# Attention pipeline rescheduled: projection, V, row-maximum and normalisation steps moved, unit numbering derived from the schedule, split waits moved into the max tiles

A Trainium2 kernel in raw Bass, reviewed for correctness before it was run.

## The reference

~~~python
import numpy as np
import jax
import jax.numpy as jnp
def _softmax(x, axis=-1):
    return jax.nn.softmax(x, axis=axis)
def _gelu(x):
    return jax.nn.gelu(x, approximate=True)
def _silu(x):
    return jax.nn.silu(x)
def _sigmoid(x):
    return jax.nn.sigmoid(x)
def _layernorm(x, axis=-1, eps=1e-05):
    m = jnp.mean(x, axis=axis, keepdims=True)
    v = jnp.var(x, axis=axis, keepdims=True)
    return (x - m) / jnp.sqrt(v + eps)
def _scatter_add(tgt, idx, src, axis=0):
    return tgt.at[idx].add(src)
def _segment_sum(src, seg, n):
    return jax.ops.segment_sum(src, seg, n)
kernel_name = 'mk_macaron_d1_jaxref_r8_30e8dd'
def setup_inputs(seed: int=0):
    np.random.seed(seed)
    _w = jnp.asarray
    def _L0_attn_setup():
        import jax, jax.numpy as jnp
        import numpy as np
        B, T, D = (4, 256, 128)
        NUM_HEADS, HEAD_DIM = (16, 64)
        ROPE_THETA = 10000.0
        def precompute_freqs_cis(dim, max_seq_len, theta=10000.0):
            inv_freq = 1.0 / theta ** (jnp.arange(0, dim, 2, dtype=jnp.float32) / dim)
            freqs = jnp.outer(jnp.arange(max_seq_len, dtype=jnp.float32), inv_freq)
            return (jnp.cos(freqs), jnp.sin(freqs))
        def apply_rotary_emb(x, cos, sin):
            c = cos[None, None, :, :]
            s = sin[None, None, :, :]
            x1, x2 = jnp.split(x.astype(jnp.float32), 2, axis=-1)
            return jnp.concatenate([x1 * c - x2 * s, x1 * s + x2 * c], axis=-1).astype(x.dtype)
        key = jax.random.key(seed)
        ks = jax.random.split(key, 5)
        scale = 1.0 / np.sqrt(D)
        return {'x': jax.random.normal(ks[0], (B, T, D), dtype=jnp.float32), 'wq': jax.random.normal(ks[1], (NUM_HEADS * HEAD_DIM, D), dtype=jnp.float32) * scale, 'wk': jax.random.normal(ks[2], (NUM_HEADS * HEAD_DIM, D), dtype=jnp.float32) * scale, 'wv': jax.random.normal(ks[3], (NUM_HEADS * HEAD_DIM, D), dtype=jnp.float32) * scale, 'wo': jax.random.normal(ks[4], (D, NUM_HEADS * HEAD_DIM), dtype=jnp.float32) * scale}
    _L0_attn_in = _L0_attn_setup()
    def _L0_ffn_setup():
        import jax, jax.numpy as jnp
        import numpy as np
        DIM = 128
        HIDDEN = 384
        SCALE = 1.0 / 127.0
        def _dequant(w_int, dtype):
            return w_int.astype(dtype) * jnp.asarray(SCALE, dtype)
        key = jax.random.key(seed)
        k_x, k_g, k_u, k_d = jax.random.split(key, 4)
        x = jax.random.normal(k_x, (4, 256, DIM), dtype=jnp.float32)
        w_gate = jax.random.randint(k_g, (HIDDEN, DIM), -127, 128, dtype=jnp.int32)
        w_up = jax.random.randint(k_u, (HIDDEN, DIM), -127, 128, dtype=jnp.int32)
        w_down = jax.random.randint(k_d, (DIM, HIDDEN), -127, 128, dtype=jnp.int32)
        return {'x': x, 'w_gate': w_gate, 'w_up': w_up, 'w_down': w_down}
    _L0_ffn_in = _L0_ffn_setup()
    _d = {'L0_attn_x': _L0_attn_in['x'], 'L0_attn_wq': _L0_attn_in['wq'], 'L0_attn_wk': _L0_attn_in['wk'], 'L0_attn_wv': _L0_attn_in['wv'], 'L0_attn_wo': _L0_attn_in['wo'], 'L0_ffn_w_gate': _L0_ffn_in['w_gate'], 'L0_ffn_w_up': _L0_ffn_in['w_up'], 'L0_ffn_w_down': _L0_ffn_in['w_down']}
    _x0 = _d['L0_attn_x']
    _d['L0_attn_x'] = jax.random.normal(jax.random.fold_in(jax.random.key(seed), 1), (4, 1024, 128), dtype=_x0.dtype)
    del _x0
    return _d
def reference(L0_attn_x, L0_attn_wq, L0_attn_wk, L0_attn_wv, L0_attn_wo, L0_ffn_w_gate, L0_ffn_w_up, L0_ffn_w_down):
    def _L0_attn_ref(x, wq, wk, wv, wo):
        import jax, jax.numpy as jnp
        import numpy as np
        B, T, D = (4, 256, 128)
        NUM_HEADS, HEAD_DIM = (16, 64)
        ROPE_THETA = 10000.0
        def precompute_freqs_cis(dim, max_seq_len, theta=10000.0):
            inv_freq = 1.0 / theta ** (jnp.arange(0, dim, 2, dtype=jnp.float32) / dim)
            freqs = jnp.outer(jnp.arange(max_seq_len, dtype=jnp.float32), inv_freq)
            return (jnp.cos(freqs), jnp.sin(freqs))
        def apply_rotary_emb(x, cos, sin):
            c = cos[None, None, :, :]
            s = sin[None, None, :, :]
            x1, x2 = jnp.split(x.astype(jnp.float32), 2, axis=-1)
            return jnp.concatenate([x1 * c - x2 * s, x1 * s + x2 * c], axis=-1).astype(x.dtype)
        batch, seq_len, _ = x.shape
        q = jnp.einsum('btd,od->bto', x, wq, preferred_element_type=jnp.float32)
        k = jnp.einsum('btd,od->bto', x, wk, preferred_element_type=jnp.float32)
        v = jnp.einsum('btd,od->bto', x, wv, preferred_element_type=jnp.float32)
        q = q.reshape(batch, seq_len, NUM_HEADS, HEAD_DIM).transpose(0, 2, 1, 3)
        k = k.reshape(batch, seq_len, NUM_HEADS, HEAD_DIM).transpose(0, 2, 1, 3)
        v = v.reshape(batch, seq_len, NUM_HEADS, HEAD_DIM).transpose(0, 2, 1, 3)
        cos, sin = precompute_freqs_cis(HEAD_DIM, seq_len, ROPE_THETA)
        q = apply_rotary_emb(q, cos, sin)
        k = apply_rotary_emb(k, cos, sin)
        scale = jnp.asarray(HEAD_DIM ** (-0.5), dtype=jnp.float32)
        scores = jnp.einsum('bhid,bhjd->bhij', q, k, preferred_element_type=jnp.float32) * scale
        causal = jnp.tril(jnp.ones((seq_len, seq_len), dtype=bool))
        scores = jnp.where(causal, scores, -jnp.inf)
        probs = jax.nn.softmax(scores, axis=-1).astype(x.dtype)
        out = jnp.einsum('bhij,bhjd->bhid', probs, v, preferred_element_type=jnp.float32).astype(x.dtype)
        out = out.transpose(0, 2, 1, 3).reshape(batch, seq_len, NUM_HEADS * HEAD_DIM)
        out = jnp.einsum('btd,od->bto', out, wo, preferred_element_type=jnp.float32)
        return out
    def _L0_ffn_ref(x, w_gate, w_up, w_down):
        import jax, jax.numpy as jnp
        import numpy as np
        DIM = 128
        HIDDEN = 384
        SCALE = 1.0 / 127.0
        def _dequant(w_int, dtype):
            return w_int.astype(dtype) * jnp.asarray(SCALE, dtype)
        wg = _dequant(w_gate, x.dtype)
        wu = _dequant(w_up, x.dtype)
        wd = _dequant(w_down, x.dtype)
        gate = jnp.einsum('bsd,hd->bsh', x, wg)
        up = jnp.einsum('bsd,hd->bsh', x, wu)
        h = jax.nn.silu(gate) * up
        return jnp.einsum('bsh,dh->bsd', h, wd)
    x = L0_attn_x
    x = x + 0.5 * _L0_ffn_ref(_layernorm(x, axis=-1), L0_ffn_w_gate, L0_ffn_w_up, L0_ffn_w_down)
    x = x + _L0_attn_ref(_layernorm(x, axis=-1), L0_attn_wq, L0_attn_wk, L0_attn_wv, L0_attn_wo)
    x = x + 0.5 * _L0_ffn_ref(_layernorm(x, axis=-1), L0_ffn_w_gate, L0_ffn_w_up, L0_ffn_w_down)
    return x
_drawn_inputs = setup_inputs
def setup_inputs(seed=0):
    import zlib
    import numpy as np
    out = dict(_drawn_inputs(seed))
    spreads = {}
    factors = {'L0_attn_wq': 8.0, 'L0_attn_wk': 8.0, 'L0_attn_wv': 8.0, 'L0_attn_wo': 8.0}
    for name, (base, spread) in spreads.items():
        noise = np.random.default_rng([zlib.crc32(name.encode()), seed]).standard_normal(out[name].shape)
        drawn = base * np.exp(spread * noise) if base else spread * noise
        out[name] = jnp.asarray(drawn.astype(out[name].dtype))
    for name, factor in factors.items():
        out[name] = (out[name] * factor).astype(out[name].dtype)
    return out
~~~

## The kernel before

This version passed the check below.

Parts that the change does not touch are left out, as marked.

~~~python
import concourse.bass as bass
from concourse import mybir
from contextlib import ExitStack
F32 = mybir.dt.float32
F32R = mybir.dt.float32r
BF16 = mybir.dt.bfloat16
INT32 = mybir.dt.int32
ACT = mybir.ActivationFunctionType
ALU = mybir.AluOpType
AX = mybir.AxisListType
BATCH, SEQ, DIM = 4, 1024, 128
HEADS, HEAD_DIM, HIDDEN = 16, 64, 384
TOKENS = BATCH * SEQ
ROPE_THETA = 10000.0
EPS = 1e-5
DEQUANT = 1.0 / 127.0
SCORE_SCALE = HEAD_DIM ** -0.5
P = 128
CHUNK = 512
N_CHUNKS = TOKENS // CHUNK
FF_TILES = HIDDEN // P
PAIRS = HEADS // 2
ALL_PAIRS = BATCH * PAIRS
BLOCKS = SEQ // P
HALF = HEAD_DIM // 2
MASKED = -1e30
EXP_AND_LN = "natural_log_exp_and_others"
def some(count):
    return not isinstance(count, int) or count > 0
def settle(engine):
    engine.nop(nofuse=True)
# ... lines 32 to 36 left out
def macaron_half(nc, tag, x, x_arrived, x_rest_arrived, weights, mean_of, eps_col, mem_a, mem_b, banks, xn_out, x_out, stored, prefetch):
    (gate_high, gate_low), (up_high, up_low), w_down = weights
    with ExitStack() as ctx:
        def sem(name):
            return ctx.enter_context(nc.semaphore(f"{tag}_{name}"))
        def sb(name, shape, dt=F32):
            return ctx.enter_context(nc.sbuf_tensor(f"{tag}_{name}", shape, dt))
# ... lines 44 to 59 left out
        K = FF_TILES
        PAIRS_OF_CHUNKS = N_CHUNKS // 2
        def cols(c):
            return bass.ds(c * CHUNK, CHUNK)
        def all_chunks(engine, chunk):
            for u in range(2):
# ... lines 66 to 71 left out
        with nc.Block() as block:
            @block.tensor
            def _(pe):
# ... lines 75 to 92 left out
                def product(out, high, low, u, k):
                    w = slice(k * P, (k + 1) * P)
                    nc.tensor.matmul(out, high[:, w], xn_high[u][:], start=True, stop=False)
                    nc.tensor.matmul(out, high[:, w], xn_low[u][:], start=False, stop=False)
                    return nc.tensor.matmul(out, low[:, w], xn_high[u][:], start=False, stop=True)
                def chunk(i, u, first, last):
                    c = 2 * i + u
# ... lines 100 to 131 left out
                    if norm_b and not (first and u == 0):
                        mean_b(c - 1, N_CHUNKS if last else c + 3)
                    down_of(2)
                if x_arrived is not None:
# ... lines 136 to 266 left out
            def _(sp):
                def body(i):
                    for u in range(2):
                        c = 2 * i + u
                        if norm_b:
                            sp.wait_ge(xn_b_done, c + 1)
                            sp.dma_start(xn_out[:, cols(c)], xn_b[u]).then_inc(stored[u], 16)
                        else:
                            sp.wait_ge(x_done, c + 1)
                            sp.dma_start(x_out[:, cols(c)], x[:, cols(c)]).then_inc(stored[u], 16)
                body(0)
                if prefetch is not None:
                    xn_cur, w_cur, w_pairs, loaded = prefetch
                    for u in range(2):
                        sp.wait_ge(stored[u], 16)
                    sp.dma_start(xn_cur[:, 0, :], xn_out[:, 0:SEQ]).then_inc(loaded[0], 16)
                    sp.dma_start(w_cur[:, 0, :], w_pairs[0]).then_inc(loaded[0], 16)
                with sp.Fori(1, PAIRS_OF_CHUNKS) as i:
                    body(i)
                if x_out is not None:
                    for u in range(2):
                        sp.wait_ge(stored[u], 16 * PAIRS_OF_CHUNKS)
def attention(nc, x, xn_dram, xn_stored, w_pairs, wo_pairs, xn_cur, w_cur, loaded, cos, sin, tables_arrived, constants,
              probs_mem, v_stage, banks):
    ones64, tri_mask, ident, ident16, mask16 = constants
    ctx = ExitStack()
    with ctx:
        def sb(name, shape, dt=F32):
            return ctx.enter_context(nc.sbuf_tensor(name, shape, dt))
        def sem(name):
            return ctx.enter_context(nc.semaphore(name))
        wo_cur = sb("wo_cur", [P, 2, DIM])
        high = [[sb(f"high_{t}{u}", [P, SEQ], F32R) for t in "qk"] for u in range(2)]
        low = [[sb(f"low_{t}{u}", [P, SEQ], F32R) for t in "qk"] for u in range(2)]
        k_hh = [[sb(f"k_hh{u}{h}", [P, SEQ], F32R) for h in range(2)] for u in range(2)]
        q_hl = [[sb(f"q_hl{u}{h}", [P, SEQ], F32R) for h in range(2)] for u in range(2)]
        k_l1 = [[sb(f"k_l1{u}{h}", [HEAD_DIM + 1, SEQ], F32R) for h in range(2)] for u in range(2)]
        q_hm = [[sb(f"q_hm{u}{h}", [HEAD_DIM + 1, SEQ], F32R) for h in range(2)] for u in range(2)]
        v_cur = sb("v_cur", [P, 2, BLOCKS, P])
        swapped = sb("swapped", [P, CHUNK])
        t_cos = sb("t_cos", [P, CHUNK])
        t_sin = sb("t_sin", [P, CHUNK])
        rotated = sb("rotated", [P, CHUNK])
        max_scratch = sb("max_scratch", [P, CHUNK])
        max_left = sb("max_left", [P, 2 * BLOCKS])
        max_all = sb("max_all", [P, 2 * BLOCKS])
        neg_max_rows = sb("neg_max_rows", [2 * BLOCKS, P], F32R)
        psum_p = [[sb(f"psum_p{c}{h}", [P, CHUNK]) for h in range(2)] for c in range(2)]
        ln_sum = sb("ln_sum", [P, CHUNK])
        inv_sum = sb("inv_sum", [P, 2, CHUNK])
        head_out = sb("head_out", [P, 2, CHUNK])
        probs = probs_mem[:].rearrange("p (s h c) -> p s h c", s=4, h=2)
        scores, out_bank = banks[0:2], banks[2:4]
        max_bank, proj_bank, norm_bank = banks[4:6], banks[6], banks[7]
        ahead_banks = banks[0:4]
        swapped_of, rotated_of = (swapped, inv_sum[:, 0, :]), (rotated, inv_sum[:, 1, :])
        t_cos_of, t_sin_of = (t_cos, head_out[:, 0, :]), (t_sin, head_out[:, 1, :])
        ones_done = sem("ones_done")
        wo_loaded = [sem(f"wo_loaded{u}") for u in range(2)]
        filled = [sem(f"filled{u}") for u in range(2)]
        v_copied = [sem(f"v_copied{u}") for u in range(2)]
        proj_full, proj_free = sem("proj_full"), sem("proj_free")
        swap_done, rope_done, add_done = sem("swap_done"), sem("rope_done"), sem("add_done")
        high_done, split_done = sem("high_done"), sem("split_done")
        max_full, max_free = sem("max_full"), sem("max_free")
        max_ready = sem("max_ready")
        scores_full, probs_done = sem("scores_full"), sem("probs_done")
        out_step, sum_step = sem("out_step"), sem("sum_step")
        norm_full, norm_free = sem("norm_full"), sem("norm_free")
        ln_sum_done, inv_done, head_done = sem("ln_sum_done"), sem("inv_done"), sem("head_done")
        STEPS = [(0, j) for j in (0, 1, 3, 2)] + [(1, j) for j in (0, 1, 7, 2, 6, 3, 5, 4)]
        LAST = [3, 11]
        NS = len(STEPS)
        DIAG = [s for s, (c, j) in enumerate(STEPS) if j >= 4 * c]
        SUMS = [s for s, (c, j) in enumerate(STEPS) if (c, j) != (1, 0)]
        MAX_TILES = [(h, i, c) for h in range(2) for i in range(BLOCKS) for c in range(i // 4 + 1)]
        NT = len(MAX_TILES) + 1
        TILES_OF_STEP = [3,3,3,3,3,3,3,3,0,0,0,0]
        FIRST_TILE = [sum(TILES_OF_STEP[:s]) for s in range(len(STEPS))]
        LAG = 2
        SLOTS = 4
        N_FILL = 16 * 14
        def first_col(s):
            c, j = STEPS[s]
            return max(0, P * (j - 4 * c))
        def proj_unit(p2, u, n):
            return 12 * p2 + 8 * u + n + 1
        def v_unit(quad, n):
            return 12 * quad + 4 + n + 1
        def sums_through(p, s):
            return len(SUMS) * p + len([t for t in SUMS if t <= s])
        def sums_before(p, s, back):
            return sums_through(p, s - back) if s >= back else sums_through(p - 1, s - back + NS)
        PROJ_AT = {1: 0, 3: 1, 5: 2, 7: 3}
        ROPE_AT = {s + 1: n for s, n in PROJ_AT.items()}
        SPLIT_AT = {s + 2: n for s, n in PROJ_AT.items()}
        ROWS_AT = 9
        V_AT = {(0, 9): 0, (0, 10): 1, (0, 11): 2, (1, 0): 3}
        block = ctx.enter_context(nc.Block())
        @block.tensor
        def _(pe):
            def project(p2, u, n, ahead=False):
                t, c = divmod(n, 2)
                if n == 0:
                    pe.wait_ge(loaded[u], 32 * (p2 + 1))
                freed = proj_unit(p2, u, 0 if ahead else n) - 1
                if some(freed):
                    pe.wait_ge(proj_free, freed)
                nc.tensor.matmul((ahead_banks[n] if ahead else proj_bank)[:], w_cur[:, u, t * P:(t + 1) * P], xn_cur[:, u, c * CHUNK:(c + 1) * CHUNK],
                                 start=True, stop=True).then_inc(proj_full, 1)
            def project_v(quad, n):
                if some(v_unit(quad, n) - 1):
                    pe.wait_ge(proj_free, v_unit(quad, n) - 1)
                for b in range(2):
                    last = nc.tensor.matmul(proj_bank[:, 256 * b:256 * (b + 1)],
                                            xn_cur[:, 0, (2 * n + b) * P:(2 * n + b + 1) * P], w_cur[:, 0, 256:512],
                                            start=True, stop=True)
                last.then_inc(proj_full, 1)
            def max_tile(p, u, k):
                h, i, c = MAX_TILES[k]
                w = CHUNK if c < i // 4 else P * (i % 4 + 1)
                if some(NT * p + k - 1 + (k == 0)):
                    pe.wait_ge(max_free, NT * p + k - 1 + (k == 0))
                rows = slice(HEAD_DIM * h, HEAD_DIM * (h + 1))
                nc.tensor.matmul(max_bank[k % 2][:, 0:w], high[u][0][rows, i * P:(i + 1) * P],
                                 high[u][1][rows, c * CHUNK:c * CHUNK + w], start=True, stop=True).then_inc(max_full, 1)
            def max_to_rows(p):
                pe.wait_ge(max_ready, p + 1)
                pe.wait_ge(max_free, NT * p + NT - 2)
                nc.tensor.matmul(max_bank[0][0:2 * BLOCKS, 0:P], max_all[:], ident[:], start=True, stop=True).then_inc(max_full, 1)
            def score(p, u, s, h):
                c, j = STEPS[s]
                x0 = first_col(s)
                q = slice(c * CHUNK + x0, (c + 1) * CHUNK)
                if some(2 * NS * p + 2 * s + h - 1):
                    pe.wait_ge(probs_done, 2 * NS * p + 2 * s + h - 1)
                nc.tensor.matmul(scores[h][:, x0:], k_hh[u][h][:, j * P:(j + 1) * P], q_hl[u][h][:, q], start=True, stop=False)
                if s in DIAG:
                    nc.tensor.matmul(scores[h][:, x0:x0 + P], ident16[:], mask16[:], start=False, stop=False)
                nc.tensor.matmul(scores[h][:, x0:], k_l1[u][h][:, j * P:(j + 1) * P], q_hm[u][h][:, q], start=False,
                                 stop=True).then_inc(scores_full, 1)
            def times_v(p, u, s):
                c, j = STEPS[s]
                x0 = first_col(s)
                if j == 0:
                    if some(2 * (p - 1) + c + 1):
                        pe.wait_ge(head_done, 2 * (p - 1) + c + 1)
                pe.wait_ge(probs_done, 2 * NS * p + 2 * s + 2)
                for h in range(2):
                    last = nc.tensor.matmul(out_bank[c][HEAD_DIM * h:HEAD_DIM * (h + 1), x0:],
                                            v_cur[:, u, j, HEAD_DIM * h:HEAD_DIM * (h + 1)], probs[:, s % SLOTS, h, x0:],
                                            start=(j == 0), stop=(s == LAST[c]))
                last.then_inc(out_step, 1)
            def sum_probs(p, c):
                pe.wait_ge(sum_step, sums_through(p, LAST[c]))
                if some(4 * p + 2 * c):
                    pe.wait_ge(norm_free, 4 * p + 2 * c)
                for h in range(2):
                    last = nc.tensor.matmul(norm_bank[HEAD_DIM * h:HEAD_DIM * (h + 1), :], ones64[:], psum_p[c][h][:],
                                            start=True, stop=True)
                last.then_inc(norm_full, 1)
            def project_out(p, i, u, c):
                if c == 0:
                    pe.wait_ge(wo_loaded[u], 16 * (i + 1))
                pe.wait_ge(head_done, 2 * p + c + 1)
                pe.wait_ge(norm_free, 4 * p + 2 * c + 1)
                nc.tensor.matmul(norm_bank[:], wo_cur[:, u, :], head_out[:, c, :], start=True, stop=True).then_inc(norm_full, 1)
            def pair(i, u, first, last):
                p = 2 * i + u
                has_prev, has_next, has_next2 = not (first and u == 0), not (last and u == 1), not last
                for s in range(NS):
                    if s == 0:
                        if first:
                            pe.wait_ge(ones_done, 4)
                        pe.wait_ge(filled[u], N_FILL * (i + 1))
                        pe.wait_ge(v_copied[u], 16 * (i + 1))
                    if s == 0 and has_next:
                        pe.wait_ge(split_done, 4 * (p + 2))
                    tiles = [FIRST_TILE[s] + k for k in range(TILES_OF_STEP[s]) if has_next]
                    for h in range(2):
                        score(p, u, s, h)
                        if tiles:
                            max_tile(p + 1, 1 - u, tiles.pop(0))
                    if s >= LAG:
                        times_v(p, u, s - LAG)
                    elif has_prev:
                        times_v(p - 1, 1 - u, s - LAG + NS)
                    for k in tiles:
                        max_tile(p + 1, 1 - u, k)
                    if s in PROJ_AT and has_next2:
                        project(i + 1, u, PROJ_AT[s])
                    if s == 2 and has_prev:
                        sum_probs(p - 1, 1)
                    if s == 4 and has_prev:
                        project_out(p - 1, i - 1 + u, 1 - u, 1)
                    if s == 6:
                        sum_probs(p, 0)
                    if s == 8:
                        project_out(p, i, u, 0)
                    if (u, s) in V_AT and has_next2:
                        project_v(i + 1, V_AT[u, s])
                    if s == ROWS_AT and has_next:
                        max_to_rows(p + 1)
            for n in range(4):
                project(0, 0, n, ahead=True)
            pe.wait_ge(split_done, 4)
            for k in range(NT - 1):
                max_tile(0, 0, k)
                if k % 3 == 1 and k < 12:
                    project_v(0, k // 3)
                elif k % 3 == 1:
                    project(0, 1, k // 3 - 4, ahead=True)
            max_to_rows(0)
            for u in range(2):
                pair(0, u, True, False)
            with pe.Fori(1, ALL_PAIRS // 2 - 1) as i:
                for u in range(2):
                    pair(i, u, False, False)
            for u in range(2):
                pair(ALL_PAIRS // 2 - 1, u, False, True)
            for s in range(NS - LAG, NS):
                times_v(ALL_PAIRS - 1, 1, s)
            sum_probs(ALL_PAIRS - 1, 1)
            project_out(ALL_PAIRS - 1, ALL_PAIRS // 2 - 1, 1, 1)
        @block.scalar
        def _(act):
            def swap(p2, u, n, ahead=False):
                act.wait_ge(proj_full, proj_unit(p2, u, n))
                used = 4 * (2 * p2 + u) + n - ahead
                if some(used):
                    act.wait_ge(rope_done, used)
                bank = ahead_banks[n] if ahead else proj_bank
                for g in range(4):
                    src = slice(HALF * (g ^ 1), HALF * (g ^ 1) + HALF)
                    last = nc.scalar.activation(swapped_of[ahead and n % 2][HALF * g:HALF * (g + 1), :], bank[src, :], ACT.Copy)
                last.then_inc(swap_done, 1)
            def keep_v(quad, n, copied0, copied1):
                act.wait_ge(proj_full, v_unit(quad, n))
                if n == 0:
                    if some(copied0):
                        act.wait_ge(v_copied[0], copied0)
                    if some(copied1):
                        act.wait_ge(v_copied[1], copied1)
                nc.scalar.activation(v_stage[:, 2 * n:2 * n + 2, :], proj_bank[:].rearrange("p (b d) -> p b d", b=2),
                                     ACT.Copy).then_inc(proj_free, 1)
            def exponentials(p, s, h):
                x0 = first_col(s)
                act.wait_ge(scores_full, 2 * NS * p + 2 * s + h + 1)
                if h == 0:
                    if some(NS * p + s - SLOTS + 1):
                        act.wait_ge(out_step, NS * p + s - SLOTS + 1)
                    if some(sums_before(p, s, SLOTS - 1)):
                        act.wait_ge(sum_step, sums_before(p, s, SLOTS - 1))
                nc.scalar.activation(probs[:, s % SLOTS, h, x0:], scores[h][:, x0:], ACT.Exp,
                                     scale=SCORE_SCALE).then_inc(probs_done, 1)
            def invert(p, c):
                act.wait_ge(norm_full, 4 * p + 2 * c + 1)
                if some(2 * p + c):
                    act.wait_ge(inv_done, 2 * p + c)
                nc.scalar.activation(ln_sum[:], norm_bank[:], ACT.Ln).then_inc(norm_free, 1)
                act.wait_ge(norm_free, 4 * p + 2 * c + 1)
                if some(2 * (p - 1) + c + 1):
                    act.wait_ge(head_done, 2 * (p - 1) + c + 1)
                nc.scalar.activation(inv_sum[:, c, :], ln_sum[:], ACT.Exp, scale=-1.0).then_inc(inv_done, 1)
            def pair(i, u, first, last):
                p = 2 * i + u
                has_prev, has_next2 = not (first and u == 0), not last
                for s in range(NS):
                    for h in range(2):
                        exponentials(p, s, h)
                    if s in PROJ_AT and has_next2:
                        swap(i + 1, u, PROJ_AT[s])
                    if s == 2 and has_prev:
                        invert(p - 1, 1)
                    if s == 6:
                        invert(p, 0)
                    if (u, s) in V_AT and has_next2:
                        keep_v(i + 1, V_AT[u, s], 16 * (i + 1), 16 * (i + 1))
            act.preload_act_table_set(EXP_AND_LN)
            for n in range(4):
                swap(0, 0, n, ahead=True)
            for n in range(4):
                keep_v(0, n, 0, 0)
            for n in range(4):
                swap(0, 1, n, ahead=True)
            for u in range(2):
                pair(0, u, True, False)
            with act.Fori(1, ALL_PAIRS // 2 - 1) as i:
                for u in range(2):
                    pair(i, u, False, False)
            for u in range(2):
                pair(ALL_PAIRS // 2 - 1, u, False, True)
            invert(ALL_PAIRS - 1, 1)
        @block.vector
        def _(dve):
            def rope_cos(p2, u, n, ahead=False):
                c, b = n % 2, ahead and n % 2
                m = 4 * (2 * p2 + u) + n
                dve.wait_ge(swap_done, m + 1)
                if some(m - ahead):
                    dve.wait_ge(add_done, m - ahead)
                bank = ahead_banks[n] if ahead else proj_bank
                nc.vector.tensor_tensor(t_cos_of[b][:], bank[:], cos[:, c * CHUNK:(c + 1) * CHUNK], ALU.mult).then_inc(proj_free, 1)
            def rope_sin(p2, u, n, ahead=False):
                c, b = n % 2, ahead and n % 2
                nc.vector.tensor_tensor(t_sin_of[b][:], swapped_of[b][:], sin[:, c * CHUNK:(c + 1) * CHUNK],
                                        ALU.mult).then_inc(rope_done, 1)
            def split_high(p2, u, n, ahead=False):
                t, c = divmod(n, 2)
                m = 4 * (2 * p2 + u) + n
                cols = slice(c * CHUNK, (c + 1) * CHUNK)
                if n == 0:
                    if some(N_FILL * p2):
                        dve.wait_ge(filled[u], N_FILL * p2)
                dve.wait_ge(add_done, m + 1)
                nc.vector.tensor_copy(high[u][t][:, cols], rotated_of[ahead and n % 2][:]).then_inc(high_done, 1)
            def split_low(p2, u, n, ahead=False):
                t, c = divmod(n, 2)
                m = 4 * (2 * p2 + u) + n
                cols = slice(c * CHUNK, (c + 1) * CHUNK)
                dve.wait_ge(high_done, m + 1)
                nc.vector.tensor_tensor(low[u][t][:, cols], rotated_of[ahead and n % 2][:],
                                        high[u][t][:, cols].bitcast(F32), ALU.subtract).then_inc(split_done, 1)
            def max_of(p, k):
                h, i, c = MAX_TILES[k]
                dve.wait_ge(max_full, NT * p + k + 1)
                col = slice(BLOCKS * h + i, BLOCKS * h + i + 1)
                if c < i // 4:
                    nc.vector.reduce_max(max_left[:, col], max_bank[k % 2][:], AX.X).then_inc(max_free, 1)
                else:
                    w = P * (i % 4 + 1)
                    if k:
                        dve.wait_ge(max_free, NT * p + k)
                    settle(dve)
                    nc.vector.tensor_tensor_reduce(out=max_scratch[:, 0:w], in0=max_bank[k % 2][:, 0:w],
                                                   in1=tri_mask[:, CHUNK - w:], scale=1.0, scalar=-3e38, op0=ALU.add,
                                                   op1=ALU.max, accum_out=max_all[:, col]).then_inc(max_free, 1)
            def join_max(p):
                dve.wait_ge(max_free, NT * p + NT - 1)
                both = max_all[:].rearrange("p (h i) -> p h i", h=2)[:, :, 4:]
                left = max_left[:].rearrange("p (h i) -> p h i", h=2)[:, :, 4:]
                nc.vector.tensor_tensor(both, both, left, ALU.max).then_inc(max_ready, 1)
            def negate_rows(p, i, u):
                dve.wait_ge(max_full, NT * p + NT)
                if some(N_FILL * (i + u)):
                    dve.wait_ge(filled[1 - u], N_FILL * (i + u))
                nc.vector.tensor_scalar(neg_max_rows[:], max_bank[0][0:2 * BLOCKS, 0:P], -1.0, None,
                                        ALU.mult).then_inc(max_free, 1)
            def normalise(p, c):
                dve.wait_ge(inv_done, 2 * p + c + 1)
                dve.wait_ge(out_step, NS * p + LAST[c] + 1)
                if some(4 * (p - 1) + 2 * c + 2):
                    dve.wait_ge(norm_full, 4 * (p - 1) + 2 * c + 2)
                nc.vector.tensor_tensor(head_out[:, c, :], out_bank[c][:], inv_sum[:, c, :], ALU.mult).then_inc(head_done, 1)
            def add_to_x(p, batch, c):
                dve.wait_ge(norm_full, 4 * p + 2 * c + 2)
                cols = bass.ds(batch * SEQ + c * CHUNK, CHUNK)
                nc.vector.tensor_tensor(x[:, cols], norm_bank[:], x[:, cols], ALU.add).then_inc(norm_free, 1)
            def pair(i, u, first, last):
                p = 2 * i + u
                has_prev, has_next, has_next2 = not (first and u == 0), not (last and u == 1), not last
                for s in range(NS):
                    for k in range(3):
                        if has_next and k < TILES_OF_STEP[s]:
                            max_of(p + 1, FIRST_TILE[s] + k)
                        if has_next2:
                            if s in ROPE_AT and k == 2:
                                rope_cos(i + 1, u, ROPE_AT[s])
                                rope_sin(i + 1, u, ROPE_AT[s])
                            if s in SPLIT_AT and k == 2:
                                split_high(i + 1, u, SPLIT_AT[s])
                                split_low(i + 1, u, SPLIT_AT[s])
                    if s == ROWS_AT - 1 and has_next:
                        join_max(p + 1)
                    if s == ROWS_AT and has_next:
                        negate_rows(p + 1, i + u, 1 - u)
                    if s == 3 and has_prev:
                        normalise(p - 1, 1)
                    if s == 7:
                        normalise(p, 0)
                    if s == 5 and has_prev:
                        add_to_x(p - 1, (2 * i + u - 1) // PAIRS, 1)
                    if s == 9:
                        add_to_x(p, i // (PAIRS // 2), 0)
            def rotate_ahead(u):
                for n in range(5):
                    if n < 4:
                        rope_cos(0, u, n, ahead=True)
                        rope_sin(0, u, n, ahead=True)
                    if n > 0:
                        split_high(0, u, n - 1, ahead=True)
                        split_low(0, u, n - 1, ahead=True)
            dve.wait_ge(tables_arrived, 32)
            rotate_ahead(0)
            for k in range(NT - 1):
                max_of(0, k)
            join_max(0)
            negate_rows(0, 0, 0)
            rotate_ahead(1)
            for u in range(2):
                pair(0, u, True, False)
            with dve.Fori(1, ALL_PAIRS // 2 - 1) as i:
                for u in range(2):
                    pair(i, u, False, False)
            for u in range(2):
                pair(ALL_PAIRS // 2 - 1, u, False, True)
            normalise(ALL_PAIRS - 1, 1)
            add_to_x(ALL_PAIRS - 1, BATCH - 1, 1)
        @block.gpsimd
        def _(pool):
            def add_terms(p2, u, n, ahead=False):
                m, b = 4 * (2 * p2 + u) + n, ahead and n % 2
                pool.wait_ge(rope_done, m + 1)
                if some(m - ahead):
                    pool.wait_ge(split_done, m - ahead)
                nc.gpsimd.tensor_tensor(rotated_of[b][:], t_cos_of[b][:], t_sin_of[b][:], ALU.add).then_inc(add_done, 1)
            def add_probs(p, s):
                c, j = STEPS[s]
                x0 = first_col(s)
                if (c, j) == (1, 0):
                    return
                pool.wait_ge(probs_done, 2 * NS * p + 2 * s + 2)
                if j == 0 or (c, j) == (1, 1):
                    if some(4 * (p - 1) + 2 * c + 1):
                        pool.wait_ge(norm_full, 4 * (p - 1) + 2 * c + 1)
                else:
                    pool.wait_ge(sum_step, sums_through(p, s) - 1)
                if (c, j) == (0, 0):
                    settle(pool)
                for h in range(2):
                    new = probs[:, s % SLOTS, h, x0:]
                    acc = psum_p[c][h]
                    if (c, j) == (0, 0):
                        last = nc.gpsimd.tensor_copy(acc[:, 0:P], new[:, 0:P])
                    elif j == 1:
                        last = nc.gpsimd.tensor_tensor(acc[:, x0:], probs[:, (s - 1) % SLOTS, h, x0:], new, ALU.add)
                    else:
                        last = nc.gpsimd.tensor_tensor(acc[:, x0:], acc[:, x0:], new, ALU.add)
                last.then_inc(sum_step, 1)
            def pair(i, u, last):
                p = 2 * i + u
                for s in range(NS):
                    add_probs(p, s)
                    if s in ROPE_AT and not last:
                        add_terms(i + 1, u, ROPE_AT[s])
            for u in range(2):
                for h in range(2):
                    nc.gpsimd.memset(k_l1[u][h][HEAD_DIM:HEAD_DIM + 1, :].bitcast(F32), 1.0).then_inc(ones_done, 1)
            pool.wait_ge(ones_done, 4)
            for u in range(2):
                for n in range(4):
                    add_terms(0, u, n, ahead=True)
            for u in range(2):
                pair(0, u, False)
            with pool.Fori(1, ALL_PAIRS // 2 - 1) as i:
                for u in range(2):
                    pair(i, u, False)
# ... lines 724 to 726 left out
        def _(sp):
            def load(p2, u, batch, w_index):
                sp.dma_start(xn_cur[:, u, :], xn_dram[:, bass.ds(batch * SEQ, SEQ)]).then_inc(loaded[u], 16)
                sp.dma_start(w_cur[:, u, :], w_pairs[w_index]).then_inc(loaded[u], 16)
            def load_wo(u, w_index):
                sp.dma_start(wo_cur[:, u, :], wo_pairs[w_index]).then_inc(wo_loaded[u], 16)
            def fill(p, u):
                (qh, kh), (ql, kl) = high[u], low[u]
                sp.wait_ge(split_done, 4 * p + 4)
                settle(sp)
                if some(2 * NS * (p - 1)):
                    sp.wait_ge(scores_full, 2 * NS * (p - 1))
                for h in range(2):
                    rows = slice(HEAD_DIM * h, HEAD_DIM * (h + 1))
                    for dst, src in ((k_hh[u][h][0:HEAD_DIM, :], kh), (k_hh[u][h][HEAD_DIM:P, :], kh),
                                     (q_hl[u][h][0:HEAD_DIM, :], qh), (q_hl[u][h][HEAD_DIM:P, :], ql),
                                     (k_l1[u][h][0:HEAD_DIM, :], kl), (q_hm[u][h][0:HEAD_DIM, :], qh)):
                        sp.dma_start(dst.bitcast(F32), src[rows, :].bitcast(F32)).then_inc(filled[u], 16)
            def copy_v(p, quad, u):
                sp.wait_ge(proj_free, v_unit(quad, 3))
                settle(sp)
                if some(NS * (p - 1)):
                    sp.wait_ge(out_step, NS * (p - 1))
                sp.dma_start(v_cur[:, u, :, :], v_stage[:, :, u * P:(u + 1) * P]).then_inc(v_copied[u], 16)
            def send_max(p, u):
# ... lines 752 to 755 left out
            def pair(i, u, first, last):
                p = 2 * i + u
                if not (last and u == 1):
                    fill(p + 1, 1 - u)
                    copy_v(p + 1, i + u, 1 - u)
                    if not (last or (last is None and u == 1)):
                        sp.wait_ge(proj_full, proj_unit(i + 1, u, 0) - 1 if not u else v_unit(i + 1, 3))
                        load(i + 1 + u, 1 - u, (2 * i + u + 3) // PAIRS, (2 * i + u + 3) % PAIRS)
                    if not (first and u == 0):
# ... lines 765 to 785 left out
def macaron(nc, x_t, w_gate_t, w_up_t, w_down_t, w_pairs, wo_pairs, cos_d, sin_d, y_t):
    xn_dram = nc.dram_tensor("xn_scratch", [P, TOKENS], F32, kind="Internal").ap()
    ctx = ExitStack()
    with ctx:
        def sb(name, shape, dt=F32):
            return ctx.enter_context(nc.sbuf_tensor(name, shape, dt))
# ... lines 792 to 802 left out
        banks = [ctx.enter_context(nc.psum_tensor(f"bank{i}", [P, CHUNK], F32)) for i in range(8)]
        def sem(name):
            return ctx.enter_context(nc.semaphore(name))
# ... lines 806 to 808 left out
        with ExitStack() as setup:
            w_int = [setup.enter_context(nc.sbuf_tensor(f"w_int{n}", [P, HIDDEN], INT32)) for n in range(3)]
            w_float = [setup.enter_context(nc.sbuf_tensor(f"w_float{n}", [P, HIDDEN], F32)) for n in range(2)]
            arrived = [setup.enter_context(nc.semaphore(f"w_arrived{n}")) for n in range(3)]
            constants = setup.enter_context(nc.semaphore("constants"))
            dequantised, high_done, low_done = (setup.enter_context(nc.semaphore(n)) for n in (
# ... lines 815 to 869 left out
def kernel(L0_attn_x, L0_attn_wq, L0_attn_wk, L0_attn_wv, L0_attn_wo, L0_ffn_w_gate, L0_ffn_w_up, L0_ffn_w_down):
# ... lines 871 to 873 left out
    def per_pair(w, heads):
        return np.asarray(w).reshape(-1, heads * HEAD_DIM, DIM).transpose(0, 2, 1)
    wq, wk = per_pair(L0_attn_wq, 2), per_pair(L0_attn_wk, 2)
    wv = np.repeat(per_pair(L0_attn_wv, 4), 2, axis=0)
# ... lines 878 to 892 left out
    args = [nc.dram_tensor(n, a.shape, mybir.dt.from_np(a.dtype), kind="ExternalInput").ap() for n, a in arrays.items()]
    y_t = nc.dram_tensor("y_t", [P, TOKENS], F32, kind="ExternalOutput").ap()
    macaron(nc, *args, y_t)
    r = run_bass_kernel_spmd(nc, [arrays], core_ids=[0])
    return np.asarray(r.results[0]["y_t"]).T.reshape(BATCH, SEQ, DIM)
~~~

## The change

The change spreads the next pair's projections, the V projections, the row-maximum transpose and the softmax normalisation more evenly over the twelve steps of a pair. The position of each user of `proj_bank` is now computed from `UNITS` and `AHEAD_UNITS`, so the semaphore counts follow the schedule tables. The single wait for all four splits at the head of a pair becomes two narrower waits inside `max_tile`: one for the q halves and the left k half, and one for the right k half. PE can therefore start a pair's scores before the last split has finished.

~~~diff
--- before.py
+++ after.py
@@ -349,20 +349,27 @@
         def first_col(s):
             c, j = STEPS[s]
             return max(0, P * (j - 4 * c))
         def proj_unit(p2, u, n):
-            return 12 * p2 + 8 * u + n + 1
+            order = AHEAD_UNITS if isinstance(p2, int) and p2 == 0 else UNITS
+            return 12 * p2 + order.index((u, n)) + 1
         def v_unit(quad, n):
-            return 12 * quad + 4 + n + 1
+            order = AHEAD_UNITS if isinstance(quad, int) and quad == 0 else UNITS
+            return 12 * quad + order.index(("v", n)) + 1
         def sums_through(p, s):
             return len(SUMS) * p + len([t for t in SUMS if t <= s])
         def sums_before(p, s, back):
             return sums_through(p, s - back) if s >= back else sums_through(p - 1, s - back + NS)
-        PROJ_AT = {1: 0, 3: 1, 5: 2, 7: 3}
+        PROJ_AT = {1: 0, 3: 1, 6: 2, 9: 3}
         ROPE_AT = {s + 1: n for s, n in PROJ_AT.items()}
         SPLIT_AT = {s + 2: n for s, n in PROJ_AT.items()}
-        ROWS_AT = 9
-        V_AT = {(0, 9): 0, (0, 10): 1, (0, 11): 2, (1, 0): 3}
+        ROWS_AT = 8
+        V_AT = {(0, 5): 0, (0, 8): 1, (0, 11): 2, (1, 0): 3}
+        SUM_AT, NORMALISE_AT, OUT_AT, ADD_AT = (7, 2), (9, 3), (10, 4), (11, 5)
+        UNITS = [unit for u in range(2) for s in range(NS) for unit in
+                 [(u, PROJ_AT.get(s))] * (s in PROJ_AT) + [("v", V_AT.get((u, s)))] * ((u, s) in V_AT)]
+        AHEAD_UNITS = [(0, n) for n in range(4)] + [("v", n) for n in range(4)] + [(1, n) for n in range(4)]
+        FIRST_RIGHT = [c for _, _, c in MAX_TILES].index(1)
         block = ctx.enter_context(nc.Block())
         @block.tensor
         def _(pe):
             def project(p2, u, n, ahead=False):
@@ -384,8 +391,12 @@
                 last.then_inc(proj_full, 1)
             def max_tile(p, u, k):
                 h, i, c = MAX_TILES[k]
                 w = CHUNK if c < i // 4 else P * (i % 4 + 1)
+                if k == 0:
+                    pe.wait_ge(split_done, 4 * p + 3)
+                if k == FIRST_RIGHT:
+                    pe.wait_ge(split_done, 4 * p + 4)
                 if some(NT * p + k - 1 + (k == 0)):
                     pe.wait_ge(max_free, NT * p + k - 1 + (k == 0))
                 rows = slice(HEAD_DIM * h, HEAD_DIM * (h + 1))
                 nc.tensor.matmul(max_bank[k % 2][:, 0:w], high[u][0][rows, i * P:(i + 1) * P],
@@ -439,10 +450,8 @@
                         if first:
                             pe.wait_ge(ones_done, 4)
                         pe.wait_ge(filled[u], N_FILL * (i + 1))
                         pe.wait_ge(v_copied[u], 16 * (i + 1))
-                    if s == 0 and has_next:
-                        pe.wait_ge(split_done, 4 * (p + 2))
                     tiles = [FIRST_TILE[s] + k for k in range(TILES_OF_STEP[s]) if has_next]
                     for h in range(2):
                         score(p, u, s, h)
                         if tiles:
@@ -454,23 +463,22 @@
                     for k in tiles:
                         max_tile(p + 1, 1 - u, k)
                     if s in PROJ_AT and has_next2:
                         project(i + 1, u, PROJ_AT[s])
-                    if s == 2 and has_prev:
+                    if s == SUM_AT[1] and has_prev:
                         sum_probs(p - 1, 1)
-                    if s == 4 and has_prev:
+                    if s == OUT_AT[1] and has_prev:
                         project_out(p - 1, i - 1 + u, 1 - u, 1)
-                    if s == 6:
+                    if s == SUM_AT[0]:
                         sum_probs(p, 0)
-                    if s == 8:
+                    if s == OUT_AT[0]:
                         project_out(p, i, u, 0)
                     if (u, s) in V_AT and has_next2:
                         project_v(i + 1, V_AT[u, s])
                     if s == ROWS_AT and has_next:
                         max_to_rows(p + 1)
             for n in range(4):
                 project(0, 0, n, ahead=True)
-            pe.wait_ge(split_done, 4)
             for k in range(NT - 1):
                 max_tile(0, 0, k)
                 if k % 3 == 1 and k < 12:
                     project_v(0, k // 3)
@@ -535,11 +543,11 @@
                     for h in range(2):
                         exponentials(p, s, h)
                     if s in PROJ_AT and has_next2:
                         swap(i + 1, u, PROJ_AT[s])
-                    if s == 2 and has_prev:
+                    if s == SUM_AT[1] and has_prev:
                         invert(p - 1, 1)
-                    if s == 6:
+                    if s == SUM_AT[0]:
                         invert(p, 0)
                     if (u, s) in V_AT and has_next2:
                         keep_v(i + 1, V_AT[u, s], 16 * (i + 1), 16 * (i + 1))
             act.preload_act_table_set(EXP_AND_LN)
@@ -639,15 +647,15 @@
                     if s == ROWS_AT - 1 and has_next:
                         join_max(p + 1)
                     if s == ROWS_AT and has_next:
                         negate_rows(p + 1, i + u, 1 - u)
-                    if s == 3 and has_prev:
+                    if s == NORMALISE_AT[1] and has_prev:
                         normalise(p - 1, 1)
-                    if s == 7:
+                    if s == NORMALISE_AT[0]:
                         normalise(p, 0)
-                    if s == 5 and has_prev:
+                    if s == ADD_AT[1] and has_prev:
                         add_to_x(p - 1, (2 * i + u - 1) // PAIRS, 1)
-                    if s == 9:
+                    if s == ADD_AT[0]:
                         add_to_x(p, i // (PAIRS // 2), 0)
             def rotate_ahead(u):
                 for n in range(5):
                     if n < 4:
~~~

## The check

The check is the build for the chip, then a run in the instruction-level simulator with its race detector on. The run must end, and the outputs must be finite and agree with the reference within bounds. The ways it can end:

A. it passes
B. a data race: two accesses to the same memory (SBUF, PSUM or DRAM) that nothing orders, a PSUM bank conflict among them
C. a semaphore race: a wait that different increments can meet, or an increment or clear that is not ordered with a wait and can change what the wait sees
D. deadlock or hang: instructions wait on each other for ever, whether the build finds the cycle, the simulator stops, or the run times out
E. NaN or inf turns up in an output or on the way
F. wrong values: finite, but they differ from the reference by more than the check allows
G. a read of memory that was never written or still holds another tile's data, or an access out of bounds
H. the build refuses the kernel: no space, an operand or instruction that the hardware rules do not allow, or a check of the builder such as low-precision accumulation
I. the chip stops the program with an error

## The review, before the run

**Unit numbering, `proj_bank`.** `UNITS` comes out as (0,0), (0,1), v0, (0,2), v1, (0,3), v2, v3, (1,0), (1,1), (1,2), (1,3). PE issues in that order: u=0 at steps 1, 3, 5, 6, 8, 9, 11, then u=1 at steps 0, 1, 3, 6, 9. Each unit waits until `proj_free` counts every earlier unit, so the ACT and DVE increments form one serial chain. The prologue takes `AHEAD_UNITS`, which gives the old numbers. Safe.

**Reloads.** `load` into slot 0 waits for `v_unit(i+1, 3)` = 12(i+1)+8. All eight readers of slot 0 have index 7 or less. Slot 1 waits for 12(i+1), which is all of the previous quad. Safe.

**`v_stage`.** `keep_v` n=0 moves from step 9 to step 5 but still waits for both `v_copied` counts. The copy needs `out_step` from steps 0 and 1 only, so ACT may stall but there is no cycle.

**`high`/`low`.** `max_tile` k=0 waits for 4p+3: both q halves and k chunk 0. `FIRST_RIGHT` is 5, the first tile with c=1, and waits for 4p+4. Tile 4 reads q block 4, which split n=1 covers. The overwrite two pairs later still waits for `filled[u]`. Safe.

**Max chain.** All 24 tiles fall in steps 0 to 7. `join_max` is at step 7 after tile 23, and `max_to_rows` and `negate_rows` are at step 8. Safe.

**`norm_bank`, `head_out`, `inv_sum`.** The order is sum at 7, normalise at 9, project out at 10, add at 11, then 2, 3, 4, 5 of the next pair. `norm_full` and `norm_free` still alternate. PE, ACT, DVE and Pool show no circular wait.

**Score banks at the first pair: least trust.** `ahead_banks = banks[0:4]` shares storage with `scores` and `out_bank`. The prologue puts unit (0,1,0) into `banks[0]`. ACT `swap(0,1,0)` and DVE `rope_cos(0,1,0)` read it there.

The first score of pair 0 overwrites `banks[0]`. Its own guard is `if some(2 * NS * p + 2 * s + h - 1)`, which is -1, so no wait is emitted. The old code had `pe.wait_ge(split_done, 4 * (p + 2))` before the scores. For p=0 that meant 8, which covered every read made by `rotate_ahead(1)`. The wait is now gone. In its place, `max_tile(1, 1, 0)` waits for 7, but the loop calls `score(p, u, s, h)` first and `max_tile` second.

The remaining waits do not replace it:
- `ones_done` comes from Pool memsets before its rope work.
- `v_copied[0]` goes back to `proj_free` 8, before units (0,1,n) are freed at 9 to 12.
- `filled[0]` ≥ 224 reaches, through `send_max`, at most `negate_rows(0, 0, 0)`. DVE runs that before `rotate_ahead(1)`. The bodies of `send_max` and the SP prologue are hidden, but neither has a visible reason to wait for the second rotation.

So PE's write to `banks[0]` is ordered after neither the DVE read nor the ACT read. The DMA latency behind `send_max` probably lets both reads finish first, so values would likely be right. That is timing, not an ordering, and the Trainium skill's page "PSUM — Partial Sum Buffer" requires semaphore guards per bank and quadrant.

The other three shared banks are covered. `score` h=1 on `banks[1]` follows the wait for 7. `times_v` on `banks[2]` starts at step 2, after the wait for 8 at tile 5, and `banks[3]` comes later still. From pair 1 on, `probs_done` guards the scores.

**Numerics, shapes, space.** The arithmetic, operands and allocations are unchanged.

A 0.18, B 0.75, C 0.02, D 0.02, E 0.005, F 0.01, G 0.005, H 0.005, I 0.005

Forecast: B

## The result

The version failed with a data race.

~~~text
PsumBankConflict: PSUM bank conflict (core 0): PE WRITE(bank0) and the earlier Activation READ(bank0) both use PSUM bank 0, partitions 0-31, and nothing orders them: the earlier instruction is Activation instruction #94 and engine PE is only synchronized with Activation instructions through #92. Two engines may not access one 2048-byte PSUM bank within the same 32-partition quadrant at the same time, reads included and whether or not their bytes overlap (here partitions 0-31 on Activation and 0-127 on PE): the bank is one single-ported RAM per partition and the hardware does not arbitrate. On trn2 the NEFF runs to completion and NRT reports TRAINIUM_NC_ERROR_TYPE_PSUM_COLLISION (NRT_EXEC_COMPLETED_WITH_ERR, code 1004), a colliding read can return corrupted data and a colliding Activation or DVE write is mostly dropped; measured for every pairing of a PE write, an Activation read or write and a DVE read or write in one block, clean across quadrants and across banks. Order the two with a semaphore wait, or put them on different banks. (neuron-cc's scheduler fences such pairs, in a pass concourse does not run; Tile serializes the accesses to each PSUM bank.)
Prior Instruction I-2550 : ACT Activation out=[dt.float32@swapped_set+16384:[[512, 32], [1, 512]]] in=[dt.float32@bank0_set:[[512, 32], [1, 512]], 0, 1, 0] func=ActivationFunctionType.Copy 
Current Instruction I-1028 :  PE Matmult wait:S[v_copied0]>=16 out=[dt.float32@bank0_set:[[512, 128], [1, 512]]] in=[dt.float32r@q_hl00_set:[[1024, 128], [1, 512]], dt.float32r@k_hh00_set:[[1024, 128], [1, 128]]] start_tensor_calc=True stop_tensor_calc=False tile_size=(128, 128) tile_position=(0, 0) 
~~~

## The repair

A later version passed the same check. Against the failing version:

~~~diff
--- before.py
+++ after.py
@@ -441,27 +441,30 @@
                     pe.wait_ge(wo_loaded[u], 16 * (i + 1))
                 pe.wait_ge(head_done, 2 * p + c + 1)
                 pe.wait_ge(norm_free, 4 * p + 2 * c + 1)
                 nc.tensor.matmul(norm_bank[:], wo_cur[:, u, :], head_out[:, c, :], start=True, stop=True).then_inc(norm_full, 1)
             def pair(i, u, first, last):
                 p = 2 * i + u
                 has_prev, has_next, has_next2 = not (first and u == 0), not (last and u == 1), not last
                 for s in range(NS):
                     if s == 0:
-                        if first:
+                        if first and u == 0:
                             pe.wait_ge(ones_done, 4)
+                            pe.wait_ge(proj_free, proj_unit(0, 1, 1))
                         pe.wait_ge(filled[u], N_FILL * (i + 1))
                         pe.wait_ge(v_copied[u], 16 * (i + 1))
                     tiles = [FIRST_TILE[s] + k for k in range(TILES_OF_STEP[s]) if has_next]
                     for h in range(2):
                         score(p, u, s, h)
                         if tiles:
                             max_tile(p + 1, 1 - u, tiles.pop(0))
+                    if first and u == 0 and s == LAG:
+                        pe.wait_ge(proj_free, proj_unit(0, 1, 3))
                     if s >= LAG:
                         times_v(p, u, s - LAG)
                     elif has_prev:
                         times_v(p - 1, 1 - u, s - LAG + NS)
                     for k in tiles:
                         max_tile(p + 1, 1 - u, k)
                     if s in PROJ_AT and has_next2:
                         project(i + 1, u, PROJ_AT[s])
                     if s == SUM_AT[1] and has_prev:
~~~

## Which parts matter

Each of these was run through the same check:

- only the part of the repair at lines 450 to 452 (from `if first:`) of the failing version: passed the check
- only the part of the repair at lines 459 to 459 (from `if s >= LAG:`) of the failing version: failed with a data race, as before

## Why

**The shared bank.** `ahead_banks = banks[0:4]` overlaps `scores, out_bank = banks[0:2], banks[2:4]`. In the prologue `project(0, 1, 0, ahead=True)` writes `banks[0]`. ACT reads it in `swap(0, 1, 0, ahead=True)` and DVE in `rope_cos(0, 1, 0, ahead=True)`. The next writer of that bank is the first score of pair 0, `score(0, 0, 0, 0)`.

**The lost order.** The score's own guard counts 2·12·0 + 2·0 + 0 − 1 = −1, so `some(...)` is false and no wait is emitted. The earlier version was protected by `pe.wait_ge(split_done, 4 * (p + 2))` at step 0. At p=0 that asks for 8, which DVE reaches only at the end of `rotate_ahead(1)`, after all reads of the four banks.

The change deletes that line. Its replacement sits inside `max_tile`: `max_tile(1, 1, 0)` waits for 4·1 + 3 = 7. The loop calls `score(p, u, s, h)` first, so the wait comes one `score` call (three matmuls) too late for `banks[0]`.

The waits left before the score do not help. `ones_done` comes from Pool memsets. `v_copied[0]` rests on `proj_free` ≥ 8, that is, on `keep_v(0, 3)`. The next ACT work after `keep_v(0, 3)` is `swap(0, 1, 0)`.

**The message.** The PE instruction waits on `S[v_copied0]>=16`, reads `k_hh00` and `q_hl00` and writes all of bank 0, which fits `score(0, 0, 0, 0)`. The ACT instruction reads 32 partitions of bank 0 and writes `swapped` at 16384, which is 32 rows of 512. That is g=1 of a swap, with source partitions 0 to 31.

It cannot be `swap(0, 0, 0)`, because `filled[0]` follows `split_done` ≥ 4 and so follows that swap. If only activations are numbered, #92 is `keep_v(0, 3)`, and #93 and #94 are g=0 and g=1 of `swap(0, 1, 0)`. The numbering rule itself is not shown.

**The repair.** `pe.wait_ge(proj_free, proj_unit(0, 1, 1))` asks for 10. Counts 9 to 12 come from `rope_cos(0, 1, n)` in order. Each of these first waits for the matching `swap_done`, so 10 means that ACT and DVE have both finished with `banks[0]` and `banks[1]`. This orders the accesses and so cures the race. The part holding this wait passed alone.

The second wait, `proj_unit(0, 1, 3)` = 12 before `times_v` at step 2, is redundant. Tile 5 (`FIRST_RIGHT`) runs at step 1 and already waits for `split_done` ≥ 8. Added alone, this part failed as before.

Narrowing `if first:` to `if first and u == 0:` drops a repeated `ones_done` wait for pair 1, which PE has already passed. It was not run on its own.

**Not settled.** The tool names only the ACT read. That the DVE read was unordered as well follows from the code shown, with `send_max` and part of the SP code left out. A wait for 9, `proj_unit(0, 1, 0)`, should be enough, since the second score already follows the wait for 7; not run.

## On a chip

The missing order is real on a chip: the tool message and the Trainium skill's page "PSUM — Partial Sum Buffer" both say that a PE write overlapping an ACT or DVE access to one bank and quadrant raises `PSUM_COLLISION` (status 1004), and that the colliding read can return wrong data. Whether this kernel would actually overlap the two is not shown; the DMAs in front of the first score may give both reads time to finish.

## The review in hindsight

The review was right, and it named the bank, the writer and the ACT reader that the tool later reported. The deciding step was to evaluate the score's guard at its first trip: "which is -1, so no wait is emitted". It then asked what the deleted `split_done` wait had covered at p=0, and noticed that "the loop calls `score(p, u, s, h)` first and `max_tile` second".

It also worked through each remaining wait. Its finding that `v_copied[0]` reaches back only to `proj_free` 8 agrees with the tool's statement that PE is synchronized with ACT only through #92, just short of the reading instruction.

Its claim that the other three shared banks are covered is consistent with the part runs for the out banks: the repair's second wait was not needed. The part runs do not test `banks[1]`, which the repair's first wait covers too. The hidden SP lines were marked as unseen rather than assumed, and the tool bore out that they supply no order against the ACT read. No real flaw stands out.

## What to carry to other kernels

When a broad wait is removed or moved to later calls, list everything it ordered, not only the data it is named after: here a wait on splits also guarded PSUM banks that the prologue shares with the main loop. Evaluate each `if some(...)` guard at the first trip, since a count of zero or less emits no wait, and that guard then gives no order after the prologue's last readers. Check also the order of calls inside the step, because a wait inside a later call does not protect an earlier write.
